# A change to a kernel

A Trainium2 kernel in raw Bass. Each change is traced through the code before it is run; then its result is given, and at the end why.

## The inputs

From the reference program:

~~~python
kernel_name = 'mk_decoder_postln_d1_seqx_r8_4ce92a'
~~~

The reference program's inputs, by name, type and shape:

~~~text
x: float32 [16, 64, 256]
ctx_512: float32 [16, 64, 64]
L0_attn_slope_rate: float32 [16, 1, 1]
L0_attn_w_qkv: float32 [256, 6144]
L0_attn_w_gate: float32 [256, 2048]
L0_attn_w_out: float32 [2048, 256]
L0_attn_rms_weight: float32 [2048]
L0_xattn_Wc: float32 [256, 256]
L0_xattn_bc: float32 [256]
L0_ffn_Wg: float32 [8, 256]
L0_ffn_w1: float32 [8, 704, 256]
L0_ffn_w3: float32 [8, 704, 256]
L0_ffn_w2: float32 [8, 256, 704]
~~~

## The kernel

This version passes the check below. Parts that the changes do not touch are left out, as marked.

~~~python
from contextlib import ExitStack
import concourse.bass as bass
import concourse.mybir as mybir
from concourse.alu_op_type import AluOpType as ALU
ACT = mybir.ActivationFunctionType
F32 = mybir.dt.float32
F32R = mybir.dt.float32r
I32 = mybir.dt.int32
U32 = mybir.dt.uint32
AX_X = mybir.AxisListType.X
P = 128
BATCHES, SEQ, HID = 16, 64, 256
T = BATCHES * SEQ
KT = HID // P
TT = T // P
H, D = 16, 128
HALF = 512
TH = HALF // P
PAIRS = H // 2
STEPS = 2 * H
GROUPS, HD = 4, 16
XH = GROUPS * 4
CTX = GROUPS * HD
ROWS = 32
NR = P // ROWS
E, INTER = 8, 704
ITILES = -(-INTER // P)
HB = INTER // 2
ITAIL = INTER - (ITILES - 1) * P
SLOTS = 4
MIN_TILES = 2 * T // P
MAX_TILES = MIN_TILES + E - 1
EPS_RMS = 1e-6
EPS_LN = 1e-5
def decoder_layer(nc, d):
    with ExitStack() as ctx:
        def sb(name, shape, dt=F32):
            return ctx.enter_context(nc.sbuf_tensor(name, shape, dt))
        def psum(name):
            return ctx.enter_context(nc.psum_tensor(name, [P, 512], F32))
        def sem(name):
            return ctx.enter_context(nc.semaphore(name))
        acc = sb("acc", [P, TT, HID])
        rms_w = sb("rms_w", [P, H])
        slope = sb("slope", [P, H])
        ident = sb("ident", [P, P])
        ones = sb("ones", [P, P])
        before = sb("before", [P, P])
        mhalf = sb("mhalf", [P, TT])
        eps_ln = sb("eps_ln", [P, 1])
        x_rows = sb("x_rows", [P, TT, HID])
        x2 = sb("x2", [P, TT, HID])
        k_all = sb("k_all", [P, BATCHES, 2, P])
        v_all = sb("v_all", [P, BATCHES, GROUPS, 2 * HD])
        wc = sb("wc", [P, KT, HID])
        wg = sb("wg", [P, KT, E])
        bc = sb("bc", [P, HID])
        st1 = sb("st1", [P, TT, 6])
        mv1 = sb("mv1", [P, TT, 2])
        rs1 = sb("rs1", [P, TT])
        z2 = [sb(f"z2_{i}", [P, HID]) for i in range(2)]
        st2 = sb("st2", [P, TT, 6])
        mv2 = sb("mv2", [P, TT, 2])
        rs2 = sb("rs2", [P, TT])
        x1T = [sb(f"x1T_{i}", [P, KT, P]) for i in range(2)]
        prob = [sb(f"prob{i}", [P, XH, SEQ]) for i in range(2)]
        pmax = sb("pmax", [P, XH])
        prob_sum = [sb(f"prob_sum{i}", [P, XH]) for i in range(2)]
        prec = [sb(f"prec{i}", [P, XH]) for i in range(2)]
        probT = [sb(f"probT{i}", [P, 4, P]) for i in range(2)]
        xo = sb("xo", [P, HID])
        xoT = sb("xoT", [P, KT, P])
        x2T = sb("x2T", [P, KT, P])
        ms = sb("ms", [P, TT])
        zero = sb("zero", [P, HID])
        numbers = sb("numbers", [P, MAX_TILES + 1])
        base = sb("base", [P, E])
        logit = sb("logit", [P, TT, E])
        best = sb("best", [P, TT, E])
        best_at = sb("best_at", [P, TT, E], U32)
        chosen = sb("chosen", [P, TT, 2])
        pick = sb("pick", [P, TT, 2, E])
        both = sb("both", [P, TT, E])
        sofar = sb("sofar", [P, TT + 1, E])
        pos = sb("pos", [P, TT, E])
        pos_of = sb("pos_of", [P, TT, 2, E])
        slot_of = sb("slot_of", [P, TT, 2], U32)
        slot = [sb(f"slot{i}", [P, TT], U32) for i in range(2)]
        lower = sb("lower", [P, TT])
        upper = sb("upper", [P, TT])
        ratio = sb("ratio", [P, TT])
        w_best = [sb(f"w_best{i}", [P, TT]) for i in range(2)]
        w_part = sb("w_part", [P, 4, TT])
        weight = [sb(f"weight{i}", [P, TT]) for i in range(2)]
        counts = sb("counts", [P, E])
        more = sb("more", [P, E, TT])
        tiles_of = sb("tiles_of", [P, E])
        run = [sb(f"run{i}", [P, E]) for i in range(2)]
        past = sb("past", [P, MAX_TILES + 1, E - 1])
        skip = sb("skip", [P, E - 1])
        skips = sb("skips", [P, MAX_TILES + 1, E - 1])
        row_f = sb("row_f", [P, MAX_TILES + 1])
        expert = sb("expert", [P, MAX_TILES + 1])
        wrap = sb("wrap", [P, MAX_TILES + 1])
        halves_of = sb("halves_of", [P, 2, MIN_TILES])
        pairs_f = sb("pairs_f", [P, 2])
        row = sb("row", [P, MAX_TILES + 1], I32)
        place = sb("place", [P, MAX_TILES + 1], I32)
        need = sb("need", [P, MAX_TILES + 1], I32)
        free_at = sb("free_at", [P, E], I32)
        seen = sb("seen", [P, 3])
        last_odd = sb("last_odd", [P, 1], I32)
        stores_lo = sb("stores_lo", [P, 2], I32)
        stores_all = sb("stores_all", [P, 2], I32)
        x_sorted = nc.dram_tensor("x_sorted", (E * T, HID), F32, kind="Internal").ap()
        y_sorted = nc.dram_tensor("y_sorted", (E * T, HID), F32, kind="Internal").ap()
        rms_r = sb("rms_r", [P, TT])
        region = ExitStack()
        def early(name, shape, dt=F32):
            return region.enter_context(nc.sbuf_tensor(name, shape, dt))
        ctx_rows = early("ctx_rows", [P, BATCHES, CTX])
        x_raw = early("x_raw", [P, KT, T])
        xh = early("xh", [P, KT, T], F32R)
        xl = early("xl", [P, KT, T], F32R)
        wa_raw = [early(f"w{a}_raw", [P, KT, 3, D]) for a in range(2)]
        wv_raw = early("wv_raw", [P, KT, 2, D])
        wo_raw = early("wo_raw", [P, 2, HID])
        wa_h = [early(f"w{a}_h", [P, KT, 3, D], F32R) for a in range(2)]
        wa_l = [early(f"w{a}_l", [P, KT, 3, D], F32R) for a in range(2)]
        wv_h = early("wv_h", [P, KT, 2 * D], F32R)
        wv_l = early("wv_l", [P, KT, 2 * D], F32R)
        wo_s = early("wo_s", [P, 2, HID])
        dist = early("dist", [P, P])
        visible = early("visible", [P, P])
        decay = early("decay", [P, H, P])
        qT = [early(f"qT{i}", [P, HALF]) for i in range(2)]
        kT = [early(f"kT{i}", [P, HALF]) for i in range(2)]
        tg = [early(f"tg{i}", [P, HALF]) for i in range(2)]
        pT = [early(f"pT{i}", [P, HALF]) for i in range(2)]
        v_sb = [early(f"v{c}", [P, TH, 2, D]) for c in range(2)]
        go = [early(f"go{a}", [P, T]) for a in range(2)]
        o_sq = [early(f"o_sq{i}", [P, HALF]) for i in range(2)]
        sq_acc = early("sq_acc", [P, T])
        region.close()
# ... lines 145 to 156 left out
        sc_all = ctx.enter_context(nc.psum_tensor("ps_qkgv", [P, NR, 512], F32))
# ... lines 158 to 195 left out
        s_x1t, s_x1T = sem("x1_turned"), sem("x1T_ready")
        s_sc, s_mx, s_sub, s_pe = sem("cross_scores"), sem("row_max"), sem("max_off"), sem("exp_done")
        s_pr = sem("sum_inverse")
        s_pt, s_pT = [sem(f"prob_turned{i}") for i in range(2)], [sem(f"probT_ready{i}") for i in range(2)]
        s_pvx, s_xo = sem("cross_values"), sem("xo_ready")
# ... lines 201 to 225 left out
        CROSS_STEPS = range(-4, TT + 2)
        def has(p):
            return 0 <= p < TT
        def expert_steps(eng, last, stage):
            stage(-1, 1, False, True, False)
            stage(0, 0, True, True, False)
            stage(1, 1, True, True, True)
            stage(2, 0, True, True, True)
            with eng.Fori(3, last, 2) as i:
                stage(i, 1, True, True, True)
                stage(i + 1, 0, True, True, True)
            stage(last, 1, True, True, True)
            stage(last + 1, 0, True, False, True)
            stage(last + 2, 1, False, False, True)
        def later(i, n):
            return i >= n if isinstance(i, int) else n <= 3
        def one(t, i):
            return t[0:1, i:i + 1] if isinstance(i, int) else t[0:1, bass.ds(i, 1)]
        @block.sync
        def _(sp):
# ... lines 246 to 279 left out
            sp.wait_ge(s_zt, 1)
            for rows in (x_sorted, y_sorted):
                sp.dma_start(rows.rearrange("(p t) n -> p t n", p=P),
                             zero[:, None, :].to_broadcast([P, E * TT, HID])).then_inc(s_xz, 16)
            def load_expert(e):
                for dst, src in ((w13[:, e % SLOTS, :, :], d["w13"][e]),
                                 (w2[:, e % SLOTS, 0:ITILES - 1, :], d["w2a"][e]),
                                 (w2[0:ITAIL, e % SLOTS, ITILES - 1, :], d["w2b"][e])):
                    sp.dma_start(dst, src).then_inc(s_we, 16)
                sp.wait_ge(s_we, 48 * (e + 1))
# ... lines 290 to 295 left out
                sp.wait_ge(s_yd, ready)
                load_expert(e)
            for half in range(2):
                ts = slice(half * TT // 2, (half + 1) * TT // 2)
                sp.wait_ge(s_x3, (half + 1) * TT // 2)
                sp.dma_start(d["out"].rearrange("(t p) n -> p t n", p=P)[:, ts, :], acc[:, ts, :]).then_inc(s_out, 16)
            sp.wait_ge(s_out, 32)
        @block.scalar
        def _(act):
            act.wait_ge(s_arg, 1)
            nc.scalar.activation(decay[:, :, :], decay[:, :, :], ACT.Exp).then_inc(s_exp, 1)
            def values(n_v, c, part, wait_free, it):
                act.wait_ge(s_pv, n_v + 1)
                if wait_free:
                    act.wait_ge(s_o, 4 * it - 1 + c)
                nc.scalar.activation(v_sb[c][:, 2 * part:2 * part + 2, :, :],
                                     ps_v[:, :].rearrange("p (j a e) -> p j a e", j=2, a=2),
                                     ACT.Silu).then_inc(s_v, 1)
            def step(it, s, first):
                n = 4 * it + s
                par = s % 2
                act.wait_ge(s_pq, n + 1)
                if not (first and s < 2):
                    act.wait_ge(s_s, n - 1)
                nc.scalar.activation(qT[par][:, :], ps_q[:, :], ACT.Silu).then_inc(s_q, 1)
                if s < 2:
                    values(4 * it + 2 * s, s, 0, not first, it)
                act.wait_ge(s_pk, n + 1)
                nc.scalar.activation(kT[par][:, :], ps_k[:, :], ACT.Silu).then_inc(s_k, 1)
                if s < 2:
                    values(4 * it + 2 * s + 1, s, 1, False, it)
                if not (first and s == 0):
                    act.wait_ge(s_go, n)
                    if not (first and s < 3):
                        act.wait_ge(s_sqa, n - 2)
                    nc.scalar.activation(o_sq[1 - par][:, :], ps_o[:, :], ACT.Square).then_inc(s_sq, 1)
                act.wait_ge(s_pg, n + 1)
                nc.scalar.activation(tg[par][:, :], ps_g[:, :], ACT.Tanh, scale=0.5).then_inc(s_g, 1)
            for s in range(4):
                step(0, s, True)
            with act.Fori(1, PAIRS) as it:
                for s in range(4):
                    step(it, s, False)
            act.wait_ge(s_go, STEPS)
            act.wait_ge(s_sqa, STEPS - 2)
            nc.scalar.activation(o_sq[(STEPS - 1) % 2][:, :], ps_o[:, :], ACT.Square).then_inc(s_sq, 1)
            def exponentials(q, heads):
                if heads[0] == 0:
                    act.wait_ge(s_sub, 2 * q + 2)
                    if q >= 2:
                        act.wait_ge(s_pr, q - 1)
                for h in heads:
                    ins = nc.scalar.activation(prob[q % 2][:, h, :], prob[q % 2][:, h, :], ACT.Exp,
                                               accum_out=prob_sum[q % 2][:, h:h + 1])
                if heads[-1] == XH - 1:
                    ins.then_inc(s_pe, 1)
            for p in CROSS_STEPS:
                if has(p + 3):
                    act.wait_ge(s_x1t, p + 4)
                    if p + 2 >= 1:
                        act.wait_ge(s_sc, p + 2)
                    nc.scalar.activation(x1T[(p + 3) % 2][:, :, :].rearrange("p k t -> p (k t)"),
                                         ps_o[:, 0:HID], ACT.Copy, scale=HD ** -0.5).then_inc(s_x1T, 1)
                if has(p - 1):
                    act.wait_ge(s_x2t, p)
                    if p >= 2:
                        act.wait_ge(s_rt, p - 1)
                    nc.scalar.activation(x2T[:, :, :].rearrange("p k t -> p (k t)"),
                                         ps_s[:, 0:HID], ACT.Copy).then_inc(s_x2T, 1)
                if has(p):
                    act.wait_ge(s_xot, p + 1)
                    if p >= 1:
                        act.wait_ge(s_wcd, p)
                    nc.scalar.activation(xoT[:, :, :].rearrange("p k t -> p (k t)"),
                                         ps_x[:, 0:HID], ACT.Copy).then_inc(s_xoT, 1)
                for b, heads in enumerate((range(0, 8), range(8, 12), range(12, XH))):
                    if has(p + 2):
                        exponentials(p + 2, heads)
                    if has(p + 1) and b < 2:
                        act.wait_ge(s_pt[b], p + 2)
                        if p >= 0:
                            act.wait_ge(s_pvx, p + 1)
                        nc.scalar.activation(probT[b][:, :, :].rearrange("p j t -> p (j t)"),
                                             ps_pt[b][:, :], ACT.Copy).then_inc(s_pT[b], 1)
            act.wait_ge(s_dif, 1)
            nc.scalar.activation(ratio[:, :], ratio[:, :], ACT.Exp).then_inc(s_rexp, 1)
            act.wait_ge(s_row, 1)
            last = act.value_load(last_odd[0:1, 0:1], min_val=MIN_TILES - 4, max_val=MAX_TILES - 5) + 3
            act.wait_ge(s_scat, 2 * TT * 16)
            def load_tile(r, par):
                act.dma_start(xt_rows[par][:, :], x_sorted[bass.ds(r, P), :]).then_inc(s_xt[par], 16)
            def row_at(i):
                return act.value_load(one(row, i), min_val=0, max_val=E * T - P)
            for i in range(2):
                load_tile(row_at(i), i)
            def expert_stage(i, par, h, t, y):
                nxt = 1 - par
                if h and t:
                    r = row_at(i + 2)
                if y:
                    r_y = row_at(i - 1)
                if h and t:
                    act.wait_ge(s_tt, i + 1)
                    load_tile(r, par)
                if h:
                    for c in range(2):
                        act.wait_ge(s_h[c], i + 1)
                        if later(i, 1):
                            act.wait_ge(s_hm[c], i)
                        nc.scalar.activation(act_h[:, c * HB:(c + 1) * HB], sc_all[:, 2 * c, 0:HB], ACT.Silu
                                             ).then_inc(s_si[c], 1)
                if t:
                    act.wait_ge(s_tt, i + 2)
                    if later(i, 1):
                        act.wait_ge(s_h[1], i)
                    nc.scalar.activation(xtT[nxt][:, :, :].rearrange("p k t -> p (k t)"), ps_x1[:, 0:HID], ACT.Copy
                                         ).then_inc(s_tT, 1)
                if y:
                    act.wait_ge(s_yr, i)
                    act.dma_start(y_sorted[bass.ds(r_y, P), :], y_rows[nxt][:, :]).then_inc(s_yst[nxt], 16)
                if h:
                    act.wait_ge(s_ht, i + 1)
                    if later(i, 1):
                        act.wait_ge(s_yd, i)
                    nc.scalar.activation(hidT[par][:, 0:4, :].rearrange("p k t -> p (k t)"), ps_s[:, :], ACT.Copy
                                         ).then_inc(s_hT[0], 1)
            expert_steps(act, last, expert_stage)
        @block.gpsimd
        def _(pool):
            nc.gpsimd.iota(dist[:, :], pattern=[[1, P]], base=0, channel_multiplier=-1,
                           allow_small_or_imprecise_dtypes=True).then_inc(s_dist, 1)
            nc.gpsimd.memset(visible[:, :], 1.0).then_inc(s_vis, 1)
            pool.wait_ge(s_vis, 1)
            nc.gpsimd.affine_select(out=visible[:, :], in_=visible[:, :], compare_op=ALU.is_ge, fill=0.0,
                                    base=0, pattern=[[1, P]], channel_multiplier=-1).then_inc(s_vis, 1)
            pool.wait_ge(s_vis, 2)
            nc.gpsimd.memset(visible[0:SEQ, SEQ:P], 0.0).then_inc(s_vis, 1)
            pool.wait_ge(s_dist, 1)
            pool.wait_ge(s_vis, 3)
            nc.gpsimd.tensor_tensor(dist[:, :], dist[:, :], visible[:, :], ALU.mult).then_inc(s_dist, 1)
            nc.gpsimd.memset(sq_acc[:, :], 0.0).then_inc(s_zero, 1)
            nc.gpsimd.memset(acc[:, :, :], 0.0).then_inc(s_zero, 1)
            pool.wait_ge(s_zero, 1)
            def add_squares(n, s):
                c = s % 2
                half = sq_acc[:, c * HALF:(c + 1) * HALF]
                pool.wait_ge(s_sq, n + 1)
                if not isinstance(n, int) or n >= 2:
                    pool.wait_ge(s_sqa, n - 1)
                nc.gpsimd.tensor_tensor(half, half, o_sq[s % 2][:, :], ALU.add).then_inc(s_sqa, 1)
            for s in range(4):
                add_squares(s, s)
            nc.gpsimd.memset(k_all[:, :, :, :], 0.0).then_inc(s_kz, 1)
            nc.gpsimd.memset(v_all[:, :, :, :], 0.0).then_inc(s_vz, 1)
            nc.gpsimd.memset(zero[:, :], 0.0).then_inc(s_zt, 1)
            nc.gpsimd.iota(numbers[:, :], pattern=[[1, MAX_TILES + 1]], base=0, channel_multiplier=0,
                           allow_small_or_imprecise_dtypes=True).then_inc(s_rc, 1)
            nc.gpsimd.iota(base[:, :], pattern=[[T, E]], base=0, channel_multiplier=0,
                           allow_small_or_imprecise_dtypes=True).then_inc(s_rc, 1)
            nc.gpsimd.memset(sofar[:, 0, :], 0.0).then_inc(s_rc, 1)
# ... lines 456 to 469 left out
            for hh in range(2):
                rows = slice(hh * SEQ, (hh + 1) * SEQ)
                pool.wait_ge(s_va, 1) if hh else pool.wait_ge(s_sqa, STEPS)
                nc.gpsimd.tensor_copy(v_all[rows, :, :, hh * HD:(hh + 1) * HD],
                                      ctx_rows[rows, :, :].rearrange("p b (g d) -> p b g d", g=GROUPS)
                                      ).then_inc(s_va, 1)
            def inv_root(out, var, eps_ready, done, count, eps):
                if eps is not None:
                    nc.gpsimd.tensor_tensor(var, var, eps, ALU.add).then_inc(eps_ready, 1)
                    pool.wait_ge(eps_ready, count)
                nc.gpsimd.tensor_tensor(out, var, mhalf[:, 0:out.shape[1]], ALU.pow).then_inc(done, 1)
            pool.wait_ge(s_const, 4)
            pool.wait_ge(s_ms, 1)
            pool.wait_ge(s_va, 2)
            inv_root(rms_r[:, :], ms[:, :], None, s_rms, 1, None)
            pool.wait_ge(s_wl, 48)
            for p in CROSS_STEPS:
                if has(p + 4):
                    q = p + 4
                    pool.wait_ge(s_m1, q + 1)
                    inv_root(rs1[:, q:q + 1], mv1[:, q, 1:2], s_e1, s_r1, q + 1, eps_ln[:, :])
                    pool.wait_ge(s_x1, q + 1)
                    nc.gpsimd.tensor_tensor(acc[:, q, :], x_rows[:, q, :], bc[:, :], ALU.add).then_inc(s_x1b, 1)
                if has(p - 2):
                    q = p - 2
                    pool.wait_ge(s_pos, q + 1)
                    nc.gpsimd.tensor_tensor(pos_of[:, q, :, :], pick[:, q, :, :],
                                            pos[:, q, None, :].to_broadcast([P, 2, E]), ALU.mult
                                            ).then_inc(s_po2, 1)
                    for n, half in enumerate((4, 2, 1)):
                        pool.wait_ge(s_po2, 4 * q + n + 1)
                        nc.gpsimd.tensor_tensor(pos_of[:, q, :, 0:half], pos_of[:, q, :, 0:half],
# ... lines 502 to 507 left out
                    for k in range(2):
                        pool.indirect_dma_start(
                            out=x_sorted, out_offset=bass.IndirectOffsetOnAxis(ap=slot_of[:, q, k:k + 1], axis=0),
                            in_=x2[:, q, :], in_offset=None).then_inc(s_scat, 16)
                if has(p):
                    pool.wait_ge(s_m2, p + 1)
                    inv_root(rs2[:, p:p + 1], mv2[:, p, 1:2], s_e2, s_r2, p + 1, eps_ln[:, :])
            def gather(k, t):
                pool.indirect_dma_start(out=y_got[k][:, t, :], out_offset=None, in_=y_sorted,
                                        in_offset=bass.IndirectOffsetOnAxis(ap=slot[k][:, t:t + 1], axis=0)
                                        ).then_inc(s_ga[k][t], 16)
            def stored(counts, nth):
                n = [pool.value_load(counts[0:1, par:par + 1], min_val=0, max_val=16 * MAX_TILES)
                     for par in range(2)]
                for par in range(2):
                    pool.wait_ge(s_yst[par], n[par])
                nc.gpsimd.tensor_tensor(seen[:, nth - 1:nth], ones[:, 0:1], ones[:, 0:1], ALU.add).then_inc(s_seen, 1)
                pool.wait_ge(s_seen, nth)
# ... lines 526 to 539 left out
        def _(dve):
# ... lines 541 to 545 left out
            def split_a(i, a, base):
                dve.wait_ge(s_wa[a], 16 * i + 16)
                nc.vector.tensor_copy(wa_h[a][:, :, :, :], wa_raw[a][:, :, :, :]).then_inc(s_hi, 1)
                dve.wait_ge(s_hi, base)
                nc.vector.tensor_tensor(wa_l[a][:, :, :, :], wa_raw[a][:, :, :, :], wa_h[a][:, :, :, :],
                                        ALU.subtract).then_inc(s_wasp[a], 1)
            def split_v(i, base):
                raw = wv_raw[:, :, :, :].rearrange("p k a e -> p k (a e)")
                dve.wait_ge(s_wv, 16 * i + 16)
                nc.vector.tensor_copy(wv_h[:, :, :], raw).then_inc(s_hi, 1)
                dve.wait_ge(s_hi, base)
                nc.vector.tensor_tensor(wv_l[:, :, :], raw, wv_h[:, :, :], ALU.subtract).then_inc(s_wvsp, 1)
# ... lines 558 to 560 left out
            dve.wait_ge(s_dist, 2)
            nc.vector.tensor_scalar(slope[:, :], slope[:, :], -1.0, None, ALU.mult).then_inc(s_arg_pre, 1)
            dve.wait_ge(s_arg_pre, 1)
            nc.vector.tensor_tensor(decay[:, :, :], dist[:, None, :].to_broadcast([P, H, P]),
                                    slope[:, :, None].to_broadcast([P, H, P]), ALU.mult).then_inc(s_arg, 1)
            dve.wait_ge(s_exp, 1)
            nc.vector.tensor_tensor(decay[:, :, :], decay[:, :, :],
                                    visible[:, None, :].to_broadcast([P, H, P]), ALU.mult).then_inc(s_decay, 1)
            def mask(m, s, it_of, early):
                dve.wait_ge(s_s, m + 1)
                if not early:
                    dve.wait_ge(s_o, m - 1)
                a = s // 2
                head = decay[:, bass.ds(2 * it_of + a, 1), :] if not isinstance(it_of, int) \
                    else decay[:, 2 * it_of + a:2 * it_of + a + 1, :]
                nc.vector.tensor_tensor(pT[s % 2][:, :].rearrange("p (j i) -> p j i", j=TH),
                                        ps_s[:, :].rearrange("p (j i) -> p j i", j=TH),
                                        head.to_broadcast([P, TH, P]), ALU.mult).then_inc(s_p, 1)
            def gate(m, s):
                a, c = s // 2, s % 2
                dve.wait_ge(s_o, m + 1)
                dve.wait_ge(s_g, m + 1)
                nc.vector.scalar_tensor_tensor(out=go[a][:, c * HALF:(c + 1) * HALF], in0=tg[s % 2][:, :],
                                               scalar=1.0, in1=ps_o[:, :], op0=ALU.add, op1=ALU.mult
                                               ).then_inc(s_go, 1)
            def add_out(i, c):
                for b in range(2):
                    dve.wait_ge(s_y[b], 2 * i + c + 1)
                    part = acc[:, TH * c + 2 * b:TH * c + 2 * b + 2, :].rearrange("p t n -> p (t n)")
                    nc.vector.tensor_tensor(part, part, ps_y[b][:, :], ALU.add).then_inc(s_ya[b], 1)
            def step(it, s, first):
                n = 4 * it + s
                last_it = it - 1 if s == 0 else it
                if not (first and s == 0):
                    mask(n - 1, (s - 1) % 4, last_it, first and s < 3)
                if s == 0:
                    if not first:
                        dve.wait_ge(s_pg, n)
                    split_a(it, 1, 3 * it + 4)
                if not (first and s == 0):
                    if not first and s in (1, 2):
                        dve.wait_ge(s_y[1], 2 * it - 1 + s - 1)
                    gate(n - 1, (s - 1) % 4)
                if s < 2 and not first:
                    add_out(it - 1, s)
            def scale_out(it):
                dve.wait_ge(s_wo, 16 * it + 16)
                for a in range(2):
                    r = rms_w[:, 2 * it + a:2 * it + a + 1] if isinstance(it, int) \
                        else rms_w[:, bass.ds(2 * it + a, 1)]
                    ins = nc.vector.tensor_scalar(wo_s[:, a, :], wo_raw[:, a, :], r, 0.5, ALU.mult, ALU.mult)
                ins.then_inc(s_wosc, 1)
            def pair(it, first, last):
                for s in range(4):
                    step(it, s, first)
                    if s == 0 and first:
                        dve.wait_ge(s_zero, 2)
                    if s == 2:
                        if not last:
                            dve.wait_ge(s_pg, 4 * it + 2)
                            split_a(it + 1, 0, 3 * it + 5)
                        scale_out(it)
                    if s == 3 and not last:
                        dve.wait_ge(s_pv, 4 * it + 4)
                        split_v(it + 1, 3 * it + 6)
            pair(0, True, False)
            with dve.Fori(1, PAIRS - 1) as it:
                pair(it, False, False)
            pair(PAIRS - 1, False, True)
            mask(STEPS - 1, 3, PAIRS - 1, False)
            add_out(PAIRS - 1, 0)
            gate(STEPS - 1, 3)
            add_out(PAIRS - 1, 1)
            dve.wait_ge(s_pms, 1)
            nc.vector.tensor_scalar(ms[:, :], ps_x[:, 0:TT], 1.0 / (H * D), EPS_RMS, ALU.mult, ALU.add
                                    ).then_inc(s_ms, 1)
            dve.wait_ge(s_xr, 16)
            dve.wait_ge(s_va, 2)
            dve.wait_ge(s_kl, 16 * 16)
            dve.wait_ge(s_rms, 1)
            for b in range(2):
                dve.wait_ge(s_ya[b], 2 * PAIRS)
            tt, tred = nc.vector.tensor_tensor, nc.vector.tensor_reduce
            for p in CROSS_STEPS:
                if has(p + 4):
                    q = p + 4
                    nc.vector.scalar_tensor_tensor(out=acc[:, q, :], in0=acc[:, q, :], scalar=rms_r[:, q:q + 1],
                                                   in1=x_rows[:, q, :], op0=ALU.mult, op1=ALU.add).then_inc(s_z1, 1)
                    dve.wait_ge(s_z1, q + 1)
                    nc.vector.bn_stats(st1[:, q, :], acc[:, q, :]).then_inc(s_b1, 1)
                    dve.wait_ge(s_b1, q + 1)
                    nc.vector.bn_aggr(mv1[:, q, :], st1[:, q, :]).then_inc(s_m1, 1)
                if has(p - 1):
                    q = p - 1
                    dve.wait_ge(s_r2, q + 1)
                    nc.vector.tensor_scalar(x2[:, q, :], z2[q % 2][:, :], mv2[:, q, 0:1], rs2[:, q:q + 1],
                                            ALU.subtract, ALU.mult).then_inc(s_x2, 1)
                if has(p + 1):
                    q = p + 1
                    dve.wait_ge(s_pe, q + 1)
                    nc.vector.reciprocal(prec[q % 2][:, :], prob_sum[q % 2][:, :]).then_inc(s_pr, 1)
                if has(p + 4):
                    q = p + 4
                    dve.wait_ge(s_r1, q + 1)
                    nc.vector.tensor_scalar(x_rows[:, q, :], acc[:, q, :], mv1[:, q, 0:1], rs1[:, q:q + 1],
                                            ALU.subtract, ALU.mult).then_inc(s_x1, 1)
                if has(p):
                    dve.wait_ge(s_pvx, p + 1)
                    dve.wait_ge(s_pr, p + 1)
                    if p >= 1:
                        dve.wait_ge(s_xot, p)
                    for b in range(2):
                        rows = slice(b * SEQ, (b + 1) * SEQ)
                        src = ps_x[:, :].rearrange("p (j b h d) -> p j b h d", b=2, h=2, d=HD)[rows, :, b, :, :]
                        tt(xo[rows, :].rearrange("p (j h d) -> p j h d", h=2, d=HD), src,
                           prec[p % 2][rows, :].rearrange("p (j h) -> p j h", h=2)[:, :, :, None]
                           .to_broadcast([SEQ, XH // 2, 2, HD]), ALU.mult).then_inc(s_xo, 1)
                if has(p - 2):
                    q = p - 2
                    dve.wait_ge(s_cnt, q + 1)
                    tt(pos[:, q, :], ps_x1[:, E:2 * E], base[:, :], ALU.add).then_inc(s_pos, 1)
                if has(p + 2):
                    q = p + 2
                    dve.wait_ge(s_sc, q + 1)
                    tred(pmax[:, :].rearrange("p (r c) -> p r c", r=NR),
                         sc_all[:, :, 0:2 * P].rearrange("p r (c t) -> p r c t", t=SEQ), AX_X, ALU.max
                         ).then_inc(s_mx, 1)
                    dve.wait_ge(s_mx, q + 1)
                    if q >= 2:
                        dve.wait_ge(s_pt[1], q - 1)
                    for f in range(2):
                        tt(prob[q % 2][:, 8 * f:8 * f + 8, :].rearrange("p (r h) t -> p r h t", r=NR),
                           sc_all[:, :, f * P:(f + 1) * P].rearrange("p r (h t) -> p r h t", h=2),
                           pmax[:, :].rearrange("p (r f h) -> p r f h", r=NR, f=2)[:, :, f, :, None]
                           .to_broadcast([P, NR, 2, SEQ]), ALU.subtract).then_inc(s_sub, 1)
                if has(p - 1):
                    q = p - 1
                    dve.wait_ge(s_rt, q + 1)
                    nc.vector.tensor_copy(logit[:, q, :], ps_x1[:, 0:E]).then_inc(s_lg, 1)
                    dve.wait_ge(s_lg, q + 1)
                    nc.vector.max(best[:, q, :], logit[:, q, :]).then_inc(s_sort, 1)
                    dve.wait_ge(s_sort, q + 1)
                    nc.vector.max_index(best_at[:, q, :], best[:, q, :], logit[:, q, :]).then_inc(s_at, 1)
                    dve.wait_ge(s_at, q + 1)
                    nc.vector.tensor_copy(chosen[:, q, :], best_at[:, q, 0:2]).then_inc(s_ch, 1)
                    dve.wait_ge(s_ch, q + 1)
                    tt(pick[:, q, :, :], numbers[:, None, 0:E].to_broadcast([P, 2, E]),
                       chosen[:, q, :, None].to_broadcast([P, 2, E]), ALU.is_equal).then_inc(s_pk2, 1)
                    dve.wait_ge(s_pk2, q + 1)
                    tt(both[:, q, :], pick[:, q, 0, :], pick[:, q, 1, :], ALU.add).then_inc(s_both, 1)
                    dve.wait_ge(s_both, 2 * q + 1)
                    tt(sofar[:, q + 1, :], sofar[:, q, :], both[:, q, :], ALU.add).then_inc(s_both, 1)
                if has(p):
                    dve.wait_ge(s_wcd, p + 1)
                    dve.wait_ge(s_x1b, p + 1)
                    tt(z2[p % 2][:, :], ps_x[:, 0:HID], acc[:, p, :], ALU.add).then_inc(s_z2, 1)
                    dve.wait_ge(s_z2, p + 1)
                    nc.vector.bn_stats(st2[:, p, :], z2[p % 2][:, :]).then_inc(s_b2, 1)
                    dve.wait_ge(s_b2, p + 1)
                    nc.vector.bn_aggr(mv2[:, p, :], st2[:, p, :]).then_inc(s_m2, 1)
            made = [0]
            def table_step(ins):
                made[0] += 1
                ins.then_inc(s_r, 1)
                dve.wait_ge(s_r, made[0])
            ts1 = nc.vector.tensor_scalar
            NT = MAX_TILES + 1
            dve.wait_ge(s_tot, 1)
            table_step(nc.vector.tensor_copy(counts[:, :], ps_s[:, 0:E]))
            table_step(ts1(counts[:, :], counts[:, :], 1.0 / P, None, ALU.mult))
            table_step(tt(more[:, :, :], counts[:, :, None].to_broadcast([P, E, TT]),
                          numbers[:, None, 0:TT].to_broadcast([P, E, TT]), ALU.is_gt))
            table_step(tred(tiles_of[:, :], more[:, :, :], AX_X, ALU.add))
            src = tiles_of
            for i, hop in enumerate((1, 2, 4)):
                dst = run[i % 2]
                nc.vector.tensor_copy(dst[:, 0:hop], src[:, 0:hop])
                table_step(tt(dst[:, hop:], src[:, hop:], src[:, 0:E - hop], ALU.add))
                src = dst
            end = src
            table_step(tt(past[:, :, :], end[:, None, 0:E - 1].to_broadcast([P, NT, E - 1]),
                          numbers[:, :, None].to_broadcast([P, NT, E - 1]), ALU.is_le))
            table_step(ts1(skip[:, :], tiles_of[:, 0:E - 1], -float(P), float(T), ALU.mult, ALU.add))
            table_step(tt(skips[:, :, :], past[:, :, :], skip[:, None, :].to_broadcast([P, NT, E - 1]), ALU.mult))
            table_step(tred(row_f[:, :], skips[:, :, :], AX_X, ALU.add))
            table_step(nc.vector.scalar_tensor_tensor(out=row_f[:, :], in0=numbers[:, :], scalar=float(P),
                                                      in1=row_f[:, :], op0=ALU.mult, op1=ALU.add))
            ts1(row[:, :], row_f[:, :], float(E * T - P), None, ALU.min)
            table_step(ts1(halves_of[:, 0, :], numbers[:, 0:MIN_TILES], 2.0, end[:, E - 1:E], ALU.mult, ALU.is_le))
            table_step(tred(pairs_f[:, 0:1], halves_of[:, 0, :], AX_X, ALU.add))
            ts1(last_odd[:, :], pairs_f[:, 0:1], 2.0, -6.0, ALU.mult, ALU.add).then_inc(s_row, 1)
# ... lines 752 to 757 left out
            table_step(tred(pairs_f[:, 1:2], halves_of[:, 1, :], AX_X, ALU.add))
            ts1(stores_lo[:, 0:1], pairs_f[:, 1:2], 16.0, None, ALU.mult)
            table_step(tt(w_part[:, 0, 0:1], end[:, E - 2:E - 1], pairs_f[:, 1:2], ALU.subtract))
            ts1(stores_lo[:, 1:2], w_part[:, 0, 0:1], 16.0, None, ALU.mult)
            ts1(stores_all[:, 0:1], pairs_f[:, 0:1], 16.0, None, ALU.mult)
            ts1(stores_all[:, 1:2], pairs_f[:, 0:1], 16.0, -16.0, ALU.mult, ALU.add)
            ts1(free_at[:, :], end[:, :], 1.0, None, ALU.add).then_inc(s_tab, 1)
            dve.wait_ge(s_po2, 4 * TT)
            tt(slot[0][:, :], pos_of[:, :, 0, 0], pos_of[:, :, 1, 0], ALU.min)
            tt(slot[1][:, :], pos_of[:, :, 0, 0], pos_of[:, :, 1, 0], ALU.max).then_inc(s_ordered, 1)
            steps_w = [0]
            def weight_step(ins):
                steps_w[0] += 1
                ins.then_inc(s_w, 1)
                dve.wait_ge(s_w, steps_w[0])
# ... lines 773 to 775 left out
            dve.wait_ge(s_rexp, 1)
            weight_step(ts1(w_best[0][:, :], ratio[:, :], 1.0, None, ALU.add))
            weight_step(nc.vector.reciprocal(w_best[0][:, :], w_best[0][:, :]))
            weight_step(tt(w_best[1][:, :], w_best[0][:, :], ratio[:, :], ALU.mult))
            tt(w_part[:, 0, :], w_best[0][:, :], lower[:, :], ALU.mult)
# ... lines 781 to 826 left out
        def _(pe):
            mm = nc.tensor.matmul
            def halves(wh, wl, xh_, xl_):
                return [(wl, xh_), (wh, xl_), (wh, xh_)]
            def project(bank, a, which, c, done):
                toks = slice(c * HALF, (c + 1) * HALF)
                passes = [(w, x, k) for w, x in ((wa_l[a], xh), (wa_h[a], xl), (wa_h[a], xh)) for k in range(KT)]
                for i, (w, x, k) in enumerate(passes):
                    ins = mm(bank[:, :], w[:, k, which, :], x[:, k, toks],
                             start=(i == 0), stop=(i == len(passes) - 1))
                ins.then_inc(done, 1)
            def values(n_v, c, part):
                if not isinstance(n_v, int) or n_v > 0:
                    pe.wait_ge(s_v, n_v)
                passes = [(x, w, k) for x, w in ((xh, wv_l), (xl, wv_h), (xh, wv_h)) for k in range(KT)]
                for j in range(2):
                    t0 = c * HALF + (2 * part + j) * P
                    for i, (x, w, k) in enumerate(passes):
                        ins = mm(ps_v[:, 2 * j * D:2 * (j + 1) * D], x[:, k, t0:t0 + P], w[:, k, :],
                                 start=(i == 0), stop=(i == len(passes) - 1))
                ins.then_inc(s_pv, 1)
            def scores(m, par):
                pe.wait_ge(s_q, m + 1)
                pe.wait_ge(s_k, m + 1)
                if not isinstance(m, int) or m > 0:
                    pe.wait_ge(s_p, m)
                for j in range(TH):
                    t = slice(j * P, (j + 1) * P)
                    ins = mm(ps_s[:, t], kT[par][:, t], qT[par][:, t], start=True, stop=True)
                ins.then_inc(s_s, 1)
            def attend(m, s, it_of):
                a, c = s // 2, s % 2
                pe.wait_ge(s_p, m + 1)
                pe.wait_ge(s_v, 4 * it_of + 2 * c + 2)
                if not isinstance(m, int) or m > 0:
                    pe.wait_ge(s_sq, m)
                for j in range(TH):
                    t = slice(j * P, (j + 1) * P)
                    ins = mm(ps_o[:, t], v_sb[c][:, j, a, :], pT[s % 2][:, t], start=True, stop=True)
                ins.then_inc(s_o, 1)
            def out_product(i, c):
                pe.wait_ge(s_go, 4 * i + 3 + c)
                pe.wait_ge(s_wosc, i + 1)
                for b in range(2):
                    if not (isinstance(i, int) and i == 0 and c == 0):
                        pe.wait_ge(s_ya[b], 2 * i + c)
                    for t in range(2):
                        t0 = (TH * c + 2 * b + t) * P
                        for a in range(2):
                            ins = mm(ps_y[b][:, t * HID:(t + 1) * HID], go[a][:, t0:t0 + P], wo_s[:, a, :],
                                     start=(a == 0), stop=(a == 1))
                    ins.then_inc(s_y[b], 1)
            def step(it, s, first):
                n = 4 * it + s
                a, c = s // 2, s % 2
                lag, lag_s, lag_it = n - 1, (s - 1) % 4, (it - 1 if s == 0 else it)
                started = not (first and s == 0)
                if c == 0:
                    pe.wait_ge(s_wasp[a], it + 1)
# ... lines 886 to 901 left out
                project(ps_g, a, 2, c, s_pg)
                if s < 2 and not first:
                    out_product(it - 1, s)
            pe.wait_ge(s_xs, 1)
# ... lines 906 to 926 left out
            def turn(bank, src, done, n=KT):
                for k in range(n):
                    ins = nc.tensor.transpose(bank[:, k * P:(k + 1) * P], src(k), ident[:, :])
                ins.then_inc(done, 1)
            for p in CROSS_STEPS:
                if has(p):
                    pe.wait_ge(s_pe, p + 1)
                    if p >= 1:
                        pe.wait_ge(s_x2T, p - 1) if p >= 2 else None
                        pe.wait_ge(s_x1T, min(p + 3, TT))
                    elif p == 0:
                        pe.wait_ge(s_x1T, 3)
                    for b in range(2):
                        if p >= 1:
                            pe.wait_ge(s_pT[b], p)
                        turn(ps_pt[b], lambda j: prob[p % 2][:, 8 * b + 2 * j:8 * b + 2 * j + 2, :]
                             .rearrange("p h t -> p (h t)"), s_pt[b], 4)
                if has(p + 3):
                    q = p + 3
                    pe.wait_ge(s_x1, q + 1)
                    if has(p):
                        pe.wait_ge(s_pT[1], p + 1)
                    elif q >= 1:
                        pe.wait_ge(s_x1T, q)
                    turn(ps_o, lambda k: x_rows[:, q, k * P:(k + 1) * P], s_x1t)
                if has(p):
                    for b in range(2):
                        pe.wait_ge(s_pT[b], p + 1)
                    if p >= 1:
                        pe.wait_ge(s_z2, p)
                    for j in range(XH // 2):
                        f, r = j // NR, j % NR
                        ins = mm(ps_x[:, 64 * j:64 * j + 64], probT[f][:, r, :],
                                 v_all[:, 2 * p:2 * p + 2, 2 * f + r // 2, :], start=True, stop=True)
                    ins.then_inc(s_pvx, 1)
                if has(p - 1):
                    q = p - 1
                    pe.wait_ge(s_x2, q + 1)
                    if has(p):
                        pe.wait_ge(s_pT[0], p + 1)
                    else:
                        pe.wait_ge(s_x2T, q)
                    turn(ps_s, lambda k: x2[:, q, k * P:(k + 1) * P], s_x2t)
                if has(p - 2):
                    q = p - 2
                    pe.wait_ge(s_both, 2 * q + 2)
                    pe.wait_ge(s_lg, q + 1)
                    mm(ps_x1[:, E:2 * E], ones[:, :], sofar[:, q, :], start=True, stop=False)
                    mm(ps_x1[:, E:2 * E], before[:, :], both[:, q, :], start=False, stop=True).then_inc(s_cnt, 1)
                if has(p + 2):
                    q = p + 2
                    pe.wait_ge(s_x1T, q + 1)
                    if q >= 1:
                        pe.wait_ge(s_sub, 2 * q)
                    for f in range(2):
                        for b in range(2):
                            for r in range(NR):
                                rows = slice(r * ROWS, (r + 1) * ROWS)
                                cols = slice(b * SEQ, (b + 1) * SEQ)
                                ins = mm(ps_sc[r][cols, f * P:(f + 1) * P], x1T[q % 2][rows, f, cols],
                                         k_all[rows, 2 * q + b, f, :], start=True, stop=True)
                    ins.then_inc(s_sc, 1)
                if has(p):
                    pe.wait_ge(s_xo, 2 * p + 2)
                    turn(ps_x, lambda k: xo[:, k * P:(k + 1) * P], s_xot)
                if has(p - 1):
                    q = p - 1
                    pe.wait_ge(s_x2T, q + 1)
# ... lines 995 to 998 left out
                    ins.then_inc(s_rt, 1)
                if has(p):
                    pe.wait_ge(s_xoT, p + 1)
                    for k in range(KT):
# ... lines 1003 to 1008 left out
            def expert_stage(i, par, h, t, y):
# ... lines 1010 to 1030 left out
                if y:
# ... lines 1032 to 1036 left out
                    for k in range(ITILES):
                        rows = P if k < ITILES - 1 else ITAIL
                        ins = mm(ps_x[:, 0:HID], hidT[nxt][0:rows, k, :],
                                 w2[0:rows, bass.ds(at1, 1), k, :].rearrange("p a n -> p (a n)"),
                                 start=(k == 0), stop=(k == ITILES - 1))
                    ins.then_inc(s_yd, 1)
                if h:
# ... lines 1044 to 1048 left out
                    for k in range(ITILES):
                        rows = P if k < ITILES - 1 else ITAIL
                        bank, col = (ps_s, k) if k < 4 else (ps_o, k - 4)
                        ins = nc.tensor.transpose(bank[0:rows, col * P:(col + 1) * P], hid[:, k * P:k * P + rows],
                                                  ident[:, :])
                    ins.then_inc(s_ht, 1)
            expert_steps(pe, last, expert_stage)
def kernel(**inputs):
# ... lines 1057 to 1084 left out
    for name, a in arrays.items():
        a = np.ascontiguousarray(a)
        sent[f"in_{name}"] = a
        d[name] = nc.dram_tensor(f"in_{name}", a.shape, mybir.dt.from_np(a.dtype), kind="ExternalInput").ap()
    d["out"] = nc.dram_tensor("out_x", (T, HID), F32, kind="ExternalOutput").ap()
# ... lines 1090 to 1093 left out
~~~

## The check

Each version is built for the chip and then run in the instruction-level simulator with its race detector on. The run must end, and the outputs must be finite and agree with the reference within bounds. A version can fail by a data race, a semaphore race, a deadlock, NaN or inf, wrong values, a read of memory that it has not written, or a refusal by the build. The simulator fills memory that was never written with NaN and refuses most reads of bytes that still belong to an earlier tile. The race detector takes semaphore waits and drains, with what follows from them, as order. Queue order serves between TensorE's matmuls and transposes, except in the row-tile case below; on another engine it does not order a compute instruction's write after an earlier compute instruction's read, whatever the distance. It also counts as data races, when nothing orders them, two engines on one PSUM bank and 32-partition quadrant, reads included; two matmuls from different row tiles of one tiling mode into one bank and quadrant; and two Pool instructions in which different Q7 cores both read or both write the same 16 partitions, the cores being counted from each operand's start partition. A wait on an engine's compute instruction covers its earlier compute instructions. Most reads of SBUF or PSUM bytes last written under another tensor's name are refused, padding included.

## Change 1, to the kernel above

~~~diff
--- before.py
+++ after.py
@@ -66,7 +66,7 @@
         prob = [sb(f"prob{i}", [P, XH, SEQ]) for i in range(2)]
         pmax = sb("pmax", [P, XH])
         prob_sum = [sb(f"prob_sum{i}", [P, XH]) for i in range(2)]
-        prec = [sb(f"prec{i}", [P, XH]) for i in range(2)]
+        prec = sb("prec", [P, XH])
         probT = [sb(f"probT{i}", [P, 4, P]) for i in range(2)]
         xo = sb("xo", [P, HID])
         xoT = sb("xoT", [P, KT, P])
@@ -368,15 +368,17 @@
                         act.wait_ge(s_wcd, p)
                     nc.scalar.activation(xoT[:, :, :].rearrange("p k t -> p (k t)"),
                                          ps_x[:, 0:HID], ACT.Copy).then_inc(s_xoT, 1)
-                for b, heads in enumerate((range(0, 8), range(8, 12), range(12, XH))):
-                    if has(p + 2):
-                        exponentials(p + 2, heads)
-                    if has(p + 1) and b < 2:
+                if has(p + 2):
+                    exponentials(p + 2, range(0, XH // 2))
+                if has(p + 1):
+                    for b in range(2):
                         act.wait_ge(s_pt[b], p + 2)
                         if p >= 0:
                             act.wait_ge(s_pvx, p + 1)
                         nc.scalar.activation(probT[b][:, :, :].rearrange("p j t -> p (j t)"),
                                              ps_pt[b][:, :], ACT.Copy).then_inc(s_pT[b], 1)
+                if has(p + 2):
+                    exponentials(p + 2, range(XH // 2, XH))
             act.wait_ge(s_dif, 1)
             nc.scalar.activation(ratio[:, :], ratio[:, :], ACT.Exp).then_inc(s_rexp, 1)
             act.wait_ge(s_row, 1)
@@ -655,16 +657,14 @@
                     dve.wait_ge(s_r2, q + 1)
                     nc.vector.tensor_scalar(x2[:, q, :], z2[q % 2][:, :], mv2[:, q, 0:1], rs2[:, q:q + 1],
                                             ALU.subtract, ALU.mult).then_inc(s_x2, 1)
-                if has(p + 1):
-                    q = p + 1
-                    dve.wait_ge(s_pe, q + 1)
-                    nc.vector.reciprocal(prec[q % 2][:, :], prob_sum[q % 2][:, :]).then_inc(s_pr, 1)
                 if has(p + 4):
                     q = p + 4
                     dve.wait_ge(s_r1, q + 1)
                     nc.vector.tensor_scalar(x_rows[:, q, :], acc[:, q, :], mv1[:, q, 0:1], rs1[:, q:q + 1],
                                             ALU.subtract, ALU.mult).then_inc(s_x1, 1)
                 if has(p):
+                    dve.wait_ge(s_pe, p + 1)
+                    nc.vector.reciprocal(prec[:, :], prob_sum[p % 2][:, :]).then_inc(s_pr, 1)
                     dve.wait_ge(s_pvx, p + 1)
                     dve.wait_ge(s_pr, p + 1)
                     if p >= 1:
@@ -673,7 +673,7 @@
                         rows = slice(b * SEQ, (b + 1) * SEQ)
                         src = ps_x[:, :].rearrange("p (j b h d) -> p j b h d", b=2, h=2, d=HD)[rows, :, b, :, :]
                         tt(xo[rows, :].rearrange("p (j h d) -> p j h d", h=2, d=HD), src,
-                           prec[p % 2][rows, :].rearrange("p (j h) -> p j h", h=2)[:, :, :, None]
+                           prec[rows, :].rearrange("p (j h) -> p j h", h=2)[:, :, :, None]
                            .to_broadcast([SEQ, XH // 2, 2, HD]), ALU.mult).then_inc(s_xo, 1)
                 if has(p - 2):
                     q = p - 2
~~~

### Trace

1. The hunks, in order.
- Declarations: `prec` goes from two `[P, XH]` tensors to one `[128, 16]` tensor, 64 bytes per partition less.
- Scalar queue: `exponentials(p + 2, ...)` goes from three parts (0-7, 8-11, 12-15) interleaved with the two `probT` copies to heads 0-7, then both copies, then heads 8-15. It touches `prob`, `prob_sum`, `probT`, `ps_pt`, `s_sub`, `s_pr`, `s_pt`, `s_pvx`, `s_pT`, `s_pe`.
- Vector queue: the `s_pe` wait and the reciprocal for step q = p+1 leave the block between `x2` and `x_rows`. They become the step-p reciprocal at the head of `has(p)`.
- Vector queue: the `xo` products read `prec[rows, :]` instead of `prec[p % 2][rows, :]`.

2. Coverage of heads. `range(0, XH // 2)` is 0-7 and starts with 0, so the `s_sub` and `s_pr` waits run. `range(XH // 2, XH)` is 8-15, and `heads[-1] == XH - 1` holds at 15, so `s_pe` rises once per step. All 16 heads get their `accum_out` column before that increment. The count is unchanged, eight in all.

3. Does one `prec` get overwritten while the previous step still reads it? The reciprocal of step p writes `prec`; the readers are the two `xo` products of step p-1 on the same queue. Queue order does not order a write after an earlier read there. A wait must lie between. In step p-1 the Vector queue later issues `tt(z2[p % 2]...).then_inc(s_z2, 1)` and then `dve.wait_ge(s_z2, p + 1)`, followed by `s_b2`. The block is under `has(p)`, exactly as the products are. Numbers: step 0 products, then a wait for `s_z2` at 1, then step 1's reciprocal; the last case is step 6 products, `s_z2` at 7, step 7's reciprocal. A wait on an engine's compute instruction covers its earlier compute instructions, so both reads are finished. That closes the single buffer.

4. Read after write on `prec`. The reciprocal of step p is the (p+1)th increment of `s_pr`, since the block now runs for p = 0 to 7. `dve.wait_ge(s_pr, p + 1)` still stands between it and the products: 1 at p = 0, 4 at p = 3, 8 at p = 7. The Trainium skill's VectorE page warns that its DRAIN does not make a same-engine read safe, and this semaphore wait is what it asks for. The values are also right: `prob_sum[p % 2]` holds step p's sums, and the `ps_x` values are those of step p by `s_pvx` at p+1.

5. Can Scalar overwrite `prob_sum[p % 2]` before the later reciprocal reads it? The next writer of that buffer is `exponentials(p + 2, ...)`, whose first part waits `act.wait_ge(s_pr, q - 1)` with q = p+2, hence `s_pr` at p+1, which is the reciprocal of step p. For q = 2 that is 1, and for q = 7 it is 6. The second half follows the same wait on the Scalar queue. `exponentials(p + 1, ...)` uses the other buffer. Ordered.

6. The later reciprocal now feeds that Scalar wait later; is there a cycle? At Scalar trip p the wait needs Vector's step-p reciprocal. That needs `s_pe` at p+1, raised by exponentials of step p in Scalar trip p-2. The Vector items ahead of it in trip p are `z1`, `x2` (needs `s_r2` at p, from Pool after step p-1's `s_m2`) and `x_rows` (needs `s_r1`). None of these needs Scalar trip p's exponentials. Scalar trip p has also already waited `s_xot` at p+1, which follows `s_xo` at 2p+2, hence the same reciprocal; so no new dependence is introduced for p from 0 to 5.

7. First trips. Scalar at p = -2 runs exponentials 0 in full, and `s_pe` becomes 1. At p = -1 it runs heads 0-7 of step 1 after `s_sub` at 4. It then waits `s_pt[0]` and `s_pt[1]` at 1, which come from TensorE trip 0. That trip needs `s_pe` at 1 and `s_x1T` at 3; the third `s_x1T` increment is in the same Scalar trip, above, for `has(2)`. Neither turn needs `s_pe` at 2. Both copies issue, then heads 8-15, and `s_pe` becomes 2.

8. A middle trip, p = 3. Scalar waits `s_pt[b]` at 5, from TensorE trip 4. Trip 4 needs `s_pe` at 5 (exponentials 4, Scalar trip 2), `s_x2T` at 3, `s_x1T` at 7 and `s_pT[b]` at 4. The seventh `s_x1T` is in Scalar trip 3, earlier in the trip. `s_pvx` at 4 is from TensorE trip 3. TensorE's tail of trip 3 includes `s_xoT` at 4, also already issued by Scalar. So moving copy 1 ahead of heads 8-15 does not require their own result. Part of TensorE's tail is left out (1003 to 1008), and nothing printed ties it to `s_pe` of step 5.

9. Last trips. At p = 6 there are no exponentials, and both copies run for step 7: `s_pt` at 8, `s_pvx` at 7. At p = 7 neither part runs. Vector's reciprocal at p = 7 needs `s_pe` at 8, raised at Scalar trip 5. No trip is missing on either side.

10. What did the removed early `s_pe` wait at q+1 cover in Vector trip p besides the reciprocal? The write that matters is `prob[q % 2]` for q = p+2, overwriting step p's probabilities. Its users are the step-p exponentials and the TensorE turns of step p. `dve.wait_ge(s_pt[1], q - 1)` is `s_pt[1]` at p+1, after both turns, and TensorE itself waited `s_pe` at p+1. The Vector wait for `s_pe` at p+1 is there too. At q = 0 and 1 there is no earlier user. `xo` is held by `s_xot`, `sc_all` by `s_sc`, `ps_x` by `s_pvx` and `s_wcd`.

11. PSUM and `probT`. Copy b reads `ps_pt[b]` only after `s_pt[b]`, and TensorE rewrites it only after `s_pT[b]` at p, as `pe.wait_ge(s_pT[b], p)` states. `probT[b]` is written after `s_pvx` at p+1, when the previous value products are done. The declaration of `ps_pt` is left out; the printed waits on `s_x2T`, `s_x1T` and `s_pT` guard `ps_s` and `ps_o` regardless of sharing.

12. Semaphore order and operands. `s_pe` still has one increment per step, all from Scalar; the next step's increment comes, as before the change, after `s_pt` waits that follow TensorE's own `s_pe` wait. `s_pr` is raised only by Vector, which waits for each. The products take one PSUM input and one SBUF input, on partitions 0-63 or 64-127 for both, legal for VectorE. `prec` is written on all 128 partitions before its first read. SBUF use falls.

13. Weighing: no printed access is left unordered and no cycle appears. The riskiest new access is the reciprocal's write into the lone `prec`, closed by `dve.wait_ge(s_z2, p + 1)` of the preceding step. The left-out lines leave a small residue of doubt. The forecast is that the version passes.

Verdict before the run: it passes the check (chance of passing: 94 in 100).

### Result

The version passed the check.

## Why change 1 passed

A near version failed with a data race:

~~~text
RaceCondition: Single-core race (core 0)
READ(prob_sum0) without proper synchronization with prior op WRITE(prob_sum0) which is Activation instruction #164, but this READ is only synchronized with Activation instructions through #163.
Prior Instruction I-319 : ACT Activation wait:S[max_off]>=2 out=[dt.float32@prob0_set:[[1024, 128], [1, 64]], dt.float32@prob_sum0_set:[[16, 128], [1, 1]]] in=[dt.float32@prob0_set:[[1024, 128], [1, 64]], 0, 1, 0] func=ActivationFunctionType.Exp 
Current Instruction I-1638 : DVE Reciprocal out=[dt.float32@prec_set:[[16, 128], [1, 16]]] in=[dt.float32@prob_sum0_set:[[16, 128], [1, 16]]]  update:S[sum_inverse]++1
~~~

From that version to this one:

~~~diff
--- before.py
+++ after.py
@@ -664,4 +664,5 @@
                                             ALU.subtract, ALU.mult).then_inc(s_x1, 1)
                 if has(p):
+                    dve.wait_ge(s_pe, p + 1)
                     nc.vector.reciprocal(prec[:, :], prob_sum[p % 2][:, :]).then_inc(s_pr, 1)
                     dve.wait_ge(s_pvx, p + 1)
~~~

The moved reciprocal reads `prob_sum[p % 2]` on the Vector queue, while Scalar fills that buffer through `accum_out`. `dve.wait_ge(s_pe, p + 1)` keeps the read behind the writes: `s_pe` rises only with head 15, the last of the second half, so it covers all 16 columns of step p.

The near version lacks exactly that line. Its message pairs DVE `Reciprocal` I-1638, reading `prob_sum0`, with ACT `Exp` I-319, whose wait `S[max_off]>=2` marks head 0 of step 0. The reader is ordered only through Activation #163 and the writer is #164. The wait that would order them, `dve.wait_ge(s_pvx, p + 1)`, which follows TensorE's own `s_pe` wait, stands after the reciprocal. What Vector had met earlier likely reaches only the second `x1T` copy, through `s_sc` and TensorE's `s_x1T` wait.

The rule, from the check's text and the message: a cross-engine read needs a semaphore wait, or what follows from one, that reaches the write. The Trainium skill's overview agrees that engines run in parallel and meet only through semaphores.

The lone `prec` holds too: `dve.wait_ge(s_z2, p + 1)` of one step precedes the next step's write.

On a chip. No chip run of this version is shown, and a pass in the simulator leaves that open.

The trace in hindsight. The forecast was right. Step 2 (`s_pe` rises once, after all 16 columns) with steps 6 and 9 (the step-p reciprocal needs `s_pe` at p+1, 8 at the last) closes the read that the near version broke. Step 13 ranks the lone `prec` as riskiest; the near run shows the more fragile spot to be the `prob_sum` read, which no step tests as a question of its own. Step 8 relied in part on left-out TensorE lines and step 11 on the unprinted declaration of `ps_pt`. The pass settles both doubts for the simulator: no cycle and no bank conflict arose.

To carry over. When a consumer moves to a later point in a software-pipelined loop, check that a wait on its producer, or one from which that order follows, still stands before it and reaches the write of the new step; a later wait that implies the same order comes too late.
